# A change to a kernel

A Trainium2 kernel in raw Bass. Each change is traced through the code before it is run; then its result is given, and at the end why.

## The inputs

From the reference program:

~~~python
kernel_name = 'mk_decoder_postln_d1_seqx_r4_cb35d7'
~~~

The reference program's inputs, by name, type and shape:

~~~text
x: float32 [4, 1024, 256]
ctx_1024: float32 [4, 64, 256]
L0_attn_W_in: float32 [512, 256]
L0_attn_conv_w: float32 [256, 1, 5]
L0_attn_conv_b: float32 [256]
L0_attn_a_param: float32 [256]
L0_attn_W_out: float32 [256, 256]
L0_attn_ln_w: float32 [256]
L0_attn_ln_b: float32 [256]
L0_xattn_Wq: float32 [256, 256]
L0_xattn_Wk: float32 [256, 256]
L0_xattn_Wv: float32 [256, 256]
L0_xattn_gru_wih: float32 [768, 256]
L0_xattn_gru_whh: float32 [768, 256]
L0_xattn_gru_bih: float32 [768]
L0_xattn_gru_bhh: float32 [768]
L0_xattn_slot_norm_w: float32 [256]
L0_xattn_input_norm_w: float32 [256]
L0_ffn_gate_w: float32 [8, 256]
L0_ffn_expert_w: float32 [8, 256, 256]
~~~

## The kernel

This version passes the check below. Parts that the changes do not touch are left out, as marked.

~~~python
from contextlib import ExitStack
import concourse.bass as bass
from concourse import mybir
ALU = mybir.AluOpType
ACT = mybir.ActivationFunctionType
F32 = mybir.dt.float32
F32R = mybir.dt.float32r
I32 = mybir.dt.int32
AX_X = mybir.AxisListType.X
P = 128
BANK = 512
EPS_LN = 1e-5
EPS_RMS = 1e-6
EPS_ATTN = 1e-6
B = 4
ITERS = 3
RSQRT_SEED = 0x5F3759DF
PASSES = ((0, 0), (1, 0), (0, 1))
def decoder_layer(nc, x, xT, ctxT, vecs, w_inT, w_outT, wq, wkT, wvT, wihT, whhT, gateT, expertT,
                  lnw, lnb, ident_in, order_in, out, x1_dram):
    TOK, D = x.shape
    M = ctxT.shape[1] // B
    T = TOK // B
    C = D // P
    J = T // BANK
    TJ = BANK // P
    NT = T // P
    G3 = wihT.shape[1]
    E = gateT.shape[1]
# ... lines 30 to 38 left out
    x1_f = x1_dram.rearrange("(p r) d -> p (r d)", p=P).rearrange("p (c b t) -> p c b t", c=C, b=B)
    out_v = out.rearrange("(b t p) d -> p b t d", b=B, p=P)
    xT_v = xT.rearrange("(c p) (b t) -> p c b t", p=P, b=B)
    def chunks(w):
        return w.rearrange("(c p) n -> p c n", p=P)
    root = ExitStack()
    with root:
        def space(stack, side=None):
            def sb(name, shape, dt=F32):
                return stack.enter_context(nc.sbuf_tensor(name, shape, dt, side=side))
            return sb
        def sem(name):
            return root.enter_context(nc.semaphore(name))
        sb = space(root)
        psum = root.enter_context(nc.psum_tensor("psum", [P, 8, BANK], F32))
        slots = [sb("slots_hi", [P, C, B, T], F32R), sb("slots_lo", [P, C, B, T], F32R)]
        full = sb("slots_full", [P, C, B, T])
        gru = sb("gru", [P, 2 * B, BANK])
        vec = sb("vec", [P, C, NV])
        ident = sb("ident", [P, P])
        mean_h = [sb(f"mean_half{h}", [P, P], F32R) for h in range(2)]
        ones_h = sb("ones_halves", [P, P], F32R)
        mean_f = sb("mean_f", [P, P])
# ... lines 62 to 64 left out
        s_hi, s_lo, sq_done, ssum_done = sem("s_hi"), sem("s_lo"), sem("sq_done"), sem("ssum_done")
# ... lines 66 to 131 left out
        fold = [sb2(f"fold{i}", [P, C, B, 2 * M], F32R) for i in range(2)]
# ... lines 133 to 137 left out
        HG = G3 // 2
# ... lines 139 to 148 left out
        GB, VB, OB, TB = 0, 2, 4, 6
# ... lines 150 to 157 left out
        with nc.Block() as block:
# ... lines 159 to 365 left out
            def _(pe):
# ... lines 367 to 400 left out
                def context_square():
# ... lines 402 to 404 left out
                    for c in range(C):
                        last = pe.matmul(psum[:, 0, 0:B * M], mean_f[:], kT[:, c, :], start=c == 0, stop=c == C - 1)
                    last.then_inc(ctx_ms, 1)
                def keys_and_values():
                    pe.wait_ge(ctx_n, C)
                    for banks, w, done in (((1, 2), wk_r, k_mm), ((3, 0), wv_r, v_mm)):
                        for c in range(C):
                            for k in range(C):
                                last = pe.matmul(psum[:, banks[c], 0:B * M], w[:, k, c * P:(c + 1) * P], cx[:, k, :],
                                                 start=k == 0, stop=k == C - 1)
                            last.then_inc(done, 1)
                def folded():
                    pe.wait_ge(k_ev, C)
                    for c in range(C):
                        for k in range(C):
                            last = pe.matmul(psum[:, 1 + c, 0:B * M], wq_r[:, k, c * P:(c + 1) * P], kT[:, k, :],
                                             start=k == 0, stop=k == C - 1)
                        last.then_inc(fold_mm, 1)
                def value_inputs():
# ... lines 424 to 426 left out
                    for b in range(B):
                        for h in range(2):
# ... lines 429 to 432 left out
                            for k in range(C):
                                last = pe.matmul(psum[:, i % 4, 0:HG], vd[:, k, b].rearrange("p h m -> p (h m)"),
# ... lines 435 to 453 left out
            def _(dve):
# ... lines 455 to 512 left out
                def low_parts():
# ... lines 514 to 521 left out
                    for b in range(B):
                        for h in range(2):
                            i = 2 * b + h
                            part = slice(h * HG, (h + 1) * HG)
# ... lines 526 to 528 left out
                def second(b):
                    for j in range(J):
                        if b == B - 1 and j == 1:
                            context_norm()
                        part = res[:, b % 2, tiles(j), :]
# ... lines 534 to 574 left out
        p1.close()
        score_mm, topped, exped, inverted = sem("score_mm"), sem("topped"), sem("exped"), sem("inverted")
        stack_hi, stack_lo, d_mm, d_ln, d_rd = sem("stack_hi"), sem("stack_lo"), sem("d_mm"), sem("d_ln"), sem("d_rd")
        attn_done, at_hi, at_lo = sem("attn_done"), sem("at_hi"), sem("at_lo")
        r_mm, hn_mm, xn_mm, z_mm = sem("r_mm"), sem("hn_mm"), sem("xn_mm"), sem("z_mm")
        r_act, z_act, n_act, t_dve, t2_dve = sem("r_act"), sem("z_act"), sem("n_act"), sem("t_dve"), sem("t2_dve")
# ... lines 581 to 596 stand in the diff
        NB = 2 * J
        def X(u):
            return gru[:, u % 3, :]
        def Z(u):
            return gru[:, 3 + u % 3, :]
        def DF(u):
# ... lines 603 to 608 stand in the diff
            return q // U, (q // C) % J, q % C
        def square_sum(f, m):
            return gru[:, NB * f + m, :] if f < 2 else ssb[:, (NB * f + m) % 2, :]
# ... lines 612 to 617 stand in the diff
                    n = NB * f + m
                    h, j = m // J, m % J
                    pe.wait_ge(ss_lo, n + 1)
                    if m == 0 and f > 0:
                        pe.wait_ge(d_ln, f)
                    for d in range(2):
                        last = pe.matmul(psum[:, S_B + j, :], mean_h[h][:], ssp[d][:, n % 2, :],
                                         start=h == 0 and d == 0, stop=h == 1 and d == 1)
                    last.then_inc(ss_mm, 1)
                def scores(f):
                    pe.wait_ge(s_hi, NB * f + NB)
                    pe.wait_ge(s_lo, NB * f + NB)
                    pe.wait_ge(ss_ln, f + 1)
                    for j in range(J):
                        todo = [(h, c, w, d) for h in range(2) for c in range(C) for w, d in PASSES]
                        for i, (h, c, w, d) in enumerate(todo):
                            b = seq(f, h)
                            last = pe.matmul(psum[:, S_B + j, :], fold[w][:, c, b, :], slots[d][:, c, b, blk(j)],
                                             start=i == 0, stop=i == len(todo) - 1)
                        last.then_inc(score_mm, 1)
                def sums(f):
                    pe.wait_ge(stack_lo, f + 1)
                    for j in range(J):
                        for d in range(2):
                            last = pe.matmul(psum[:, S_B + j, :], ones_h[:], stack[d][:, blk(j)],
                                             start=d == 0, stop=d == 1)
                    last.then_inc(d_mm, 1)
                def unit(k, q, between=None):
# ... lines 646 to 654 left out
                    def run(bank, pairs, start=True, stop=True):
                        for i, (w, d) in enumerate(pairs):
                            last = pe.matmul(psum[:, bank, :], w, d, start=start and i == 0,
# ... lines 658 to 677 left out
                    run(Z_B + u % 2, hidden(1) + update(1)).then_inc(z_mm, 1)
# ... lines 679 to 682 left out
                for m in range(NB):
                    mean_squares(0, m)
                scores(0)
                sums(0)
                mean_squares(1, 0)
                mean_squares(1, 1)
# ... lines 689 to 706 stand in the diff
                    n = NB * f + m
                    act.wait_ge(ssum_done, n + 1)
                    if n > 1:
                        act.wait_ge(ss_mm, n - 1)
                    act.activation(ssp[0][:, n % 2, :], square_sum(f, m), ACT.Copy).then_inc(ss_hi, 1)
                def rms(f):
                    act.wait_ge(ss_mm, NB * f + NB)
                    if f > 0:
                        act.wait_ge(attn_done, f)
                    act.preload_act_table_set("natural_log_exp_and_others")
                    act.activation(pair_banks(inv), psum[:, S_B:S_B + J, :], ACT.Ln,
                                   bias=epsc[:, 0:1]).then_inc(ss_ln, 1)
                    act.wait_ge(ss_ln, f + 1)
                    act.activation(inv[:], inv[:], ACT.Exp, scale=-0.5).then_inc(rstd_done, 1)
                def exponentials(f):
                    act.wait_ge(topped, 2 * f + 2)
                    act.activation(sc[:], sc[:], ACT.Exp, bias=small[:, 1:2],
                                   accum_out=small[:, 2:3]).then_inc(exped, 1)
                def normaliser(f):
                    act.wait_ge(d_mm, f + 1)
                    act.preload_act_table_set("natural_log_exp_and_others")
                    act.activation(pair_banks(inv), psum[:, S_B:S_B + J, :], ACT.Ln,
                                   bias=epsc[:, 1:2]).then_inc(d_ln, 1)
                    act.wait_ge(d_ln, f + 1)
                    act.activation(inv[:], inv[:], ACT.Exp, scale=-1.0).then_inc(d_rd, 1)
                def r_gate(k, q):
                    c, u = q % C, QU * k + q
                    act.wait_ge(r_mm, u + 1)
                    if u > 2:
                        act.wait_ge(s_dve, u - 2)
                    act.activation(X(u), psum[:, R_B + u % 2, :], ACT.Sigmoid,
                                   bias=brz[:, c, 0:1]).then_inc(r_act, 1)
                def n_gate(k, q):
                    c, u = q % C, QU * k + q
                    act.wait_ge(t2_dve, u + 1)
                    act.activation(X(u), X(u), ACT.Tanh, bias=col(c, V_BIH + 2)).then_inc(n_act, 1)
                def z_gate(k, q):
                    c, u = q % C, QU * k + q
                    act.wait_ge(z_mm, u + 1)
                    if u > 2:
                        act.wait_ge(s_dve, u - 2)
                    act.activation(Z(u), psum[:, Z_B + u % 2, :], ACT.Sigmoid,
                                   bias=brz[:, c, 1:2]).then_inc(z_act, 1)
                def squares(k, m):
                    h, j = m // J, m % J
                    act.wait_ge(s_dve, QU * k + C * (m + 1))
                    act.wait_ge(ssum_done, NB * (k + 2) + m)
                    act.activation(sqb[:], full[:, :, seq(k, h), blk(j)], ACT.Square).then_inc(sq_done, 1)
# ... lines 755 to 757 left out
                rms(0)
                ss_high(1, 0)
                ss_high(1, 1)
                exponentials(0)
                normaliser(0)
# ... lines 763 to 770 stand in the diff
                    if prev:
                        squares(k - 1, 3)
                    r_gate(k, 1)
                    if prev:
                        ss_high(k + 1, 3)
# ... lines 776 to 783 stand in the diff
                        squares(k, 0)
                    r_gate(k, 3)
                    if later:
                        ss_high(k + 2, 0)
# ... lines 788 to 795 stand in the diff
                        squares(k, 1)
                    r_gate(k, 5)
                    if later:
                        ss_high(k + 2, 1)
# ... lines 800 to 807 stand in the diff
                        squares(k, 2)
                    r_gate(k, 7)
                    if later:
# ... lines 811 to 816 stand in the diff
                    h, j, c = place(q)
                    u = QU * k + q
                    pool.wait_ge(n_act, u + 1)
                    if u > 1:
                        pool.wait_ge(e_dve, u - 1)
                    pool.tensor_tensor(DF(u), full[:, c, seq(k, h), blk(j)], X(u), ALU.subtract).then_inc(d_pool, 1)
                def add_squares(k, m):
# ... lines 824 to 826 left out
                    pool.wait_ge(ss_lo, n - 1)
                    pool.tensor_tensor(square_sum(f, m), sqb[:, 0, :], sqb[:, 1, :], ALU.add).then_inc(ssum_done, 1)
                def low(k, m, c):
                    h, j = m // J, m % J
                    b = seq(k, h)
                    pool.wait_ge(s_hi, NB * (k + 2) + m + 1)
                    last = pool.tensor_tensor(slots[1][:, c, b, blk(j)], full[:, c, b, blk(j)],
# ... lines 834 to 841 stand in the diff
                        low(k - 1, 3, 0)
                    difference(k, 1)
                    if prev:
                        low(k - 1, 3, 1)
                    for m in range(3):
                        difference(k, 2 * m + 2)
                        if later:
                            add_squares(k, m)
                            low(k, m, 0)
# ... lines 851 to 856 stand in the diff
                    n = NB * f + m
                    dve.wait_ge(ss_hi, n + 1)
                    dve.tensor_tensor(ssp[1][:, n % 2, :], square_sum(f, m), ssp[0][:, n % 2, :].bitcast(F32),
                                      ALU.subtract).then_inc(ss_lo, 1)
                def tops(f):
                    dve.wait_ge(rstd_done, f + 1)
                    dve.wait_ge(score_mm, J * f + J)
                    dve.tensor_tensor_reduce(pair_banks(sc), psum[:, S_B:S_B + J, :], pair_banks(inv), scale=1.0,
                                             scalar=-3.0e38, op0=ALU.mult, op1=ALU.max,
                                             accum_out=small[:, 0:1]).then_inc(topped, 1)
                    dve.wait_ge(topped, 2 * f + 1)
                    dve.tensor_scalar(small[:, 1:2], small[:, 0:1], -1.0, None, ALU.mult).then_inc(topped, 1)
                def weights(f):
                    dve.wait_ge(exped, f + 1)
                    dve.reciprocal(small[:, 3:4], small[:, 2:3]).then_inc(inverted, 1)
                    dve.wait_ge(inverted, f + 1)
                    dve.tensor_scalar(stack[0][:], sc[:], small[:, 3:4], None, ALU.mult).then_inc(stack_hi, 1)
                    dve.wait_ge(stack_hi, f + 1)
                    dve.scalar_tensor_tensor(out=stack[1][:], in0=sc[:], scalar=small[:, 3:4],
                                             in1=stack[0][:].bitcast(F32), op0=ALU.mult,
                                             op1=ALU.subtract).then_inc(stack_lo, 1)
                def attention(f):
# ... lines 879 to 892 left out
                def candidate(k, q):
                    c, u = q % C, QU * k + q
                    dve.wait_ge(r_act, u + 1)
                    dve.wait_ge(hn_mm, u + 1)
                    dve.scalar_tensor_tensor(out=X(u), in0=psum[:, HN_B, :], scalar=col(c, V_BHH + 2), in1=X(u),
                                             op0=ALU.add, op1=ALU.mult).then_inc(t_dve, 1)
                    dve.wait_ge(t_dve, u + 1)
                    dve.wait_ge(xn_mm, u + 1)
                    dve.tensor_tensor(X(u), psum[:, XN_B, :], X(u), ALU.add).then_inc(t2_dve, 1)
# ... lines 902 to 909 left out
                def high(k, m):
                    h, j = m // J, m % J
                    dve.wait_ge(s_dve, QU * k + C * (m + 1))
                    dve.tensor_copy(slots[0][:, :, seq(k, h), blk(j)],
                                    full[:, :, seq(k, h), blk(j)]).then_inc(s_hi, 1)
# ... lines 915 to 918 left out
                tops(0)
                weights(0)
                attention(0)
                ss_low(1, 2)
                ss_low(1, 3)
                def settle(k, q):
# ... lines 925 to 932 stand in the diff
                    candidate(k, 1)
                    settle(k, 0)
                    if prev:
# ... lines 936 to 950 stand in the diff
                    if later:
# ... lines 952 to 988 stand in the diff
        rt = sb5("route_tmp", [P, TJ, E])
        mx = sb5("mx", [P, 2, TJ])
        epsv = sb5("eps_var", [P, 2, TJ])
        yg = sb5("y_group", [P, 2, TJ, D])
        og = sb5("out_group", [P, 2, TJ, D])
        st3 = sb5("st3", [P, TJ, 6])
# ... lines 995 to 1028 stand in the diff
                    sp.dma_start(out_v[:, b, j * TJ:(j + 1) * TJ], og[:, i % 2]).then_inc(out_saved[i % 2], 16)
                for r in range(2):
# ... lines 1031 to 1061 stand in the diff
            @block.scalar
            def _(act):
# ... lines 1064 to 1081 stand in the diff
                    act.wait_ge(ln_done, i + 1)
                    act.activation(rs3[:, i % 2, :], rs3[:, i % 2, :], ACT.Exp, scale=-0.5).then_inc(rs_done, 1)
                def normalise(i):
                    act.wait_ge(nm_done, i + 1)
                    if i > 1:
                        act.wait_ge(out_saved[i % 2], 16 * (i // 2))
                    for t in range(TJ):
# ... lines 1089 to 1101 stand in the diff
                    if i + 1 < NB3:
                        copy_stats(i + 1)
                    if i > 0:
                        normalise(i - 1)
                    if i + 2 < NB3:
                        prepare(i + 2)
                    inverse(i)
# ... lines 1109 to 1130 stand in the diff
                    if i > 1:
                        pe.wait_ge(routed, i - 1)
                    for t in range(TJ):
                        last = pe.transpose(psum[:, SC_B + i % 2, t * NS:(t + 1) * NS],
# ... lines 1135 to 1142 stand in the diff
                            pe.wait_ge(ew_lo, p + 1)
                        else:
# ... lines 1145 to 1164 stand in the diff
                    if i + 1 < NB3:
                        scores(i + 1)
                    expert(i, 1)
                    if i + 1 < NB3:
                        stat_transpose(i + 1)
                    expert(i, 2)
# ... lines 1171 to 1185 stand in the diff
                    rows = psum[:, SC_B + i % 2, 0:TJ * NS].rearrange("p (t n) -> p t n", n=NS)
                    scores = rows[:, :, 0:E]
                    def each(a):
                        return a.rearrange("p (t n) -> p t n", n=1).broadcast_to([P, TJ, E])
                    ranks = order[:].rearrange("p (t n) -> p t n", t=1).broadcast_to([P, TJ, E])
                    dve.wait_ge(stat_T, i + 1)
# ... lines 1192 to 1201 left out
                def combine(i, t):
# ... lines 1203 to 1206 left out
                    for e in range(E):
# ... lines 1208 to 1210 left out
                        part = psum[:, EB + e // 2, (e % 2) * D:(e % 2 + 1) * D]
                        pick = sel[:, i % 2, t, e:e + 1]
                        if e:
                            dve.scalar_tensor_tensor(out=y, in0=part, scalar=pick, in1=y, op0=ALU.mult,
                                                     op1=ALU.add).then_inc(acc, 1)
                        else:
                            dve.tensor_scalar(y, part, pick, None, ALU.mult).then_inc(acc, 1)
                    dve.wait_ge(acc, E * (n + 1))
                    dve.bn_stats(st3[:, t, :], y).then_inc(bn_done, 1)
                def variance(i):
                    dve.wait_ge(bn_done, TJ * (i + 1))
                    for t in range(TJ):
                        dve.bn_aggr(mv3[:, i % 2, t, :], st3[:, t, :]).then_inc(agg, 1)
                    dve.wait_ge(agg, TJ * (i + 1))
                    dve.tensor_tensor(mv3[:, i % 2, :, 1], mv3[:, i % 2, :, 1], epsv[:, i % 2, :],
                                      ALU.add).then_inc(var_done, 1)
                def offset(i):
# ... lines 1228 to 1253 stand in the diff
                        combine(i, t)
                        if t == 0 and i > 0:
                            offset(i - 1)
                        if t == 2 and i + 1 < NB3:
                            choose(i + 1)
# ... lines 1259 to 1264 stand in the diff
           L0_attn_ln_b, L0_xattn_Wq, L0_xattn_Wk, L0_xattn_Wv, L0_xattn_gru_wih, L0_xattn_gru_whh,
           L0_xattn_gru_bih, L0_xattn_gru_bhh, L0_xattn_slot_norm_w, L0_xattn_input_norm_w, L0_ffn_gate_w,
           L0_ffn_expert_w):
# ... lines 1268 to 1303 left out
~~~

## The check

Each version is built for the chip and then run in the instruction-level simulator with its race detector on. The run must end, and the outputs must be finite and agree with the reference within bounds. A version can fail by a data race, a semaphore race, a deadlock, NaN or inf, wrong values, a read of memory that it has not written, or a refusal by the build. The simulator fills memory that was never written with NaN and refuses most reads of bytes that still belong to an earlier tile.

## Change 1, to the kernel above

~~~diff
--- before.py
+++ after.py
@@ -581,16 +581,37 @@
         d_pool, e_dve, s_dve = sem("d_pool"), sem("e_dve"), sem("s_dve")
         ss_hi, ss_lo, ss_mm, ss_ln, rstd_done = (
             sem("ss_hi"), sem("ss_lo"), sem("ss_mm"), sem("ss_ln"), sem("rstd_done"))
+        x1_first = [sem(f"x1_first_{r}") for r in range(2)]
+        x1_in3 = [sem(f"x1_in3_{r}") for r in range(4)]
+        ew_in = [sem(f"ew_in_{q}") for q in range(4)]
+        gw_in, g_zero, g_set, g_mean, g_cent = sem("gw_in"), sem("g_zero"), sem("g_set"), sem("g_mean"), sem("g_cent")
+        g_hi, g_lo = sem("g_hi"), sem("g_lo")
+        ew_id, ew_mean, ew_cent, ew_hi, ew_lo = (
+            sem("ew_id"), sem("ew_mean"), sem("ew_cent"), sem("ew_hi"), sem("ew_lo"))
+        w_add, w_hi, w_lo, w_sq, w_ss = sem("w_add"), sem("w_hi"), sem("w_lo"), sem("w_sq"), sem("w_ss")
+        stat_mm, stat_cp, stat_T, route, routed = (
+            sem("stat_mm"), sem("stat_cp"), sem("stat_T"), sem("route"), sem("routed"))
+        e_mm, acc, bn_done, var_done, ln_done, rs_done = (
+            sem("e_mm"), sem("acc"), sem("bn_done"), sem("var_done"), sem("ln_done"), sem("rs_done"))
+        agg, nm_done, out_ready = sem("agg"), sem("nm_done"), sem("out_ready")
+        out_saved = [sem(f"out_saved_{r}") for r in range(2)]
+        place = ExitStack()
+        sb0 = space(place)
+        wsq = sb0("w_squares", [P, C, BANK])
+        wss = sb0("w_square_sum", [P, 2, BANK])
+        place.close()
         tmp = ExitStack()
         sb4 = space(tmp)
+        ssp = [sb4(f"ss_part{i}", [P, 2, BANK], F32R) for i in range(2)]
         inv = sb4("inv", [P, T])
         sc = sb4("sc", [P, T])
         stack = [sb4(f"stack{i}", [P, T], F32R) for i in range(2)]
         at = [sb4(f"at{i}", [P, T], F32R) for i in range(3)]
-        ssp = [sb4(f"ss_part{i}", [P, 2, BANK], F32R) for i in range(2)]
         ssb = sb4("ss_block", [P, 2, BANK])
         sqb = sb4("sq_block", [P, C, BANK])
         small = sb4("small", [P, 4])
+        sq_w = sb4("sq_w", [P, P])
+        gw_raw = sb4("w_gate_raw", [P, C, E])
         R_B, Z_B, HN_B, XN_B, S_B = 0, 2, 4, 5, 6
         PAIRS = ITERS * 2
         QU = 2 * U
@@ -603,6 +624,21 @@
             return gru[:, 6 + u % 2, :]
         def blk(j):
             return slice(j * BANK, (j + 1) * BANK)
+        LAST = PAIRS - 1
+        EP = E * D // BANK
+        NB3 = J * B
+        ew = [slots[i][:, :, 0:2, :].rearrange("p c b t -> p c (b t)") for i in range(2)]
+        gw = [fold[i][:, :, 0, :] for i in range(2)]
+        raws = [a[:].rearrange("p (c n) -> p c n", c=C) for a in (inv, sc)]
+        firsts = [sqb[:], ssb[:]]
+        def block_of(i):
+            return i // J, blk(i % J)
+        def piece(q):
+            return slice(q * BANK, (q + 1) * BANK)
+        def parts(i, d):
+            if i == 0:
+                return pair_banks(stack[d])
+            return slots[d][:, :, 2 + (i - 1) // 2 % 2, blk((i - 1) % 2)]
         def seq(k, h):
             return 2 * (k % 2) + h
         def place(q):
@@ -612,6 +648,23 @@
         def pair_banks(t):
             return t[:].rearrange("p (j n) -> p j n", j=J)
         with nc.Block() as block:
+            @block.sync
+            def _(sp):
+                def load_w(q):
+                    sp.dma_start(raws[q % 2], chunks(expertT)[:, :, piece(q)]).then_inc(ew_in[q], 16)
+                sp.dma_start(gw_raw[:], chunks(gateT)).then_inc(gw_in, 16)
+                sp.wait_ge(ssum_done, NB * PAIRS)
+                sp.wait_ge(ss_hi, NB * PAIRS)
+                sp.wait_ge(ss_lo, NB * PAIRS)
+                for i in range(2):
+                    b, cols = block_of(i)
+                    sp.dma_start(firsts[i], x1_f[:, :, b, cols]).then_inc(x1_first[i], 16)
+                sp.wait_ge(at_lo, 2 * PAIRS)
+                load_w(0)
+                load_w(1)
+                for q in range(2, 4):
+                    sp.wait_ge(ew_lo, q - 1)
+                    load_w(q)
             @block.tensor
             def _(pe):
                 def mean_squares(f, m):
@@ -689,18 +742,56 @@
                 def first_squares(f):
                     mean_squares(f, 0)
                     mean_squares(f, 1)
-                for k in range(PAIRS):
-                    more, later = k + 1 < PAIRS, k + 2 < PAIRS
+                def weight_mean(q):
+                    pe.wait_ge(ew_id, C * (q + 1))
+                    if q > 1:
+                        pe.wait_ge(ew_cent, q - 1)
+                        pe.wait_ge(g_cent, 1)
+                    for c in range(C):
+                        last = pe.matmul(psum[:, S_B + q % 2, :], mean_f[:], raws[q % 2][:, c, :],
+                                         start=c == 0, stop=c == C - 1)
+                    last.then_inc(ew_mean, 1)
+                def gate_mean():
+                    pe.wait_ge(gw_in, 16)
+                    pe.wait_ge(ew_cent, 2)
+                    for c in range(C):
+                        last = pe.matmul(psum[:, S_B, 0:E], mean_f[:], gw_raw[:, c, :], start=c == 0, stop=c == C - 1)
+                    last.then_inc(g_mean, 1)
+                def first_scores():
+                    pe.wait_ge(g_lo, 1)
+                    pe.wait_ge(g_set, 1)
+                    pe.wait_ge(ew_cent, 4)
+                    pe.wait_ge(w_lo, 1)
+                    todo = [(gw[w][:, c, :], parts(0, d)[:, c, :]) for c in range(C) for w, d in PASSES]
+                    for n, (w, d) in enumerate(todo):
+                        pe.matmul(psum[:, S_B + 1, :], w, d, start=n == 0, stop=False)
+                    pe.wait_ge(w_ss, 1)
+                    pe.matmul(psum[:, S_B + 1, :], sq_w[:], wss[:, 0, :], start=False, stop=True).then_inc(stat_mm, 1)
+                for k in range(LAST):
+                    later = k + 2 < PAIRS
                     unit(k, 0)
-                    unit(k, 1, {"XN": lambda: mean_squares(k + 1, 2)} if more else None)
-                    unit(k, 2, {"R": lambda: mean_squares(k + 1, 3)} if more else None)
-                    if more:
-                        scores(k + 1)
+                    unit(k, 1, {"XN": lambda: mean_squares(k + 1, 2)})
+                    unit(k, 2, {"R": lambda: mean_squares(k + 1, 3)})
+                    scores(k + 1)
                     unit(k, 3)
                     unit(k, 4)
-                    unit(k, 5, {"XN": lambda: sums(k + 1)} if more else None)
+                    unit(k, 5, {"XN": lambda: sums(k + 1)})
                     unit(k, 6)
                     unit(k, 7, {"R": lambda: first_squares(k + 2)} if later else None)
+                unit(LAST, 0)
+                unit(LAST, 1)
+                pe.wait_ge(d_ln, PAIRS)
+                weight_mean(0)
+                weight_mean(1)
+                unit(LAST, 2)
+                unit(LAST, 3)
+                gate_mean()
+                unit(LAST, 4)
+                unit(LAST, 5, {"XN": lambda: weight_mean(2)})
+                unit(LAST, 6)
+                weight_mean(3)
+                unit(LAST, 7)
+                first_scores()
             @block.scalar
             def _(act):
                 def ss_high(f, m):
@@ -763,8 +854,20 @@
                 ss_high(1, 2)
                 ss_high(1, 3)
                 act.wait_ge(ss_lo, 2 * NB)
-                for k in range(PAIRS):
-                    more, later, prev = k + 1 < PAIRS, k + 2 < PAIRS, 0 < k < PAIRS - 1
+                def weights_hi(q):
+                    act.wait_ge(ew_cent, q + 1)
+                    act.activation(ew[0][:, :, piece(q)], raws[q % 2], ACT.Copy).then_inc(ew_hi, 1)
+                def gate_hi():
+                    act.wait_ge(g_cent, 1)
+                    act.wait_ge(g_zero, 1)
+                    act.activation(gw[0][:, :, 0:E], gw_raw[:], ACT.Copy).then_inc(g_hi, 1)
+                def first_block():
+                    b, cols = block_of(0)
+                    act.wait_ge(w_add, 1)
+                    act.activation(parts(0, 0), full[:, :, b, cols], ACT.Copy).then_inc(w_hi, 1)
+                    act.activation(wsq[:], full[:, :, b, cols], ACT.Square).then_inc(w_sq, 1)
+                for k in range(LAST):
+                    later, prev = k + 2 < PAIRS, k > 0
                     r_gate(k, 0)
                     n_gate(k, 0)
                     z_gate(k, 0)
@@ -776,8 +879,7 @@
                     n_gate(k, 1)
                     z_gate(k, 1)
                     r_gate(k, 2)
-                    if more:
-                        rms(k + 1)
+                    rms(k + 1)
                     n_gate(k, 2)
                     z_gate(k, 2)
                     if later:
@@ -788,8 +890,7 @@
                     n_gate(k, 3)
                     z_gate(k, 3)
                     r_gate(k, 4)
-                    if more:
-                        exponentials(k + 1)
+                    exponentials(k + 1)
                     n_gate(k, 4)
                     z_gate(k, 4)
                     if later:
@@ -800,8 +901,7 @@
                     n_gate(k, 5)
                     z_gate(k, 5)
                     r_gate(k, 6)
-                    if more:
-                        normaliser(k + 1)
+                    normaliser(k + 1)
                     n_gate(k, 6)
                     z_gate(k, 6)
                     if later:
@@ -811,6 +911,23 @@
                         ss_high(k + 2, 2)
                     n_gate(k, 7)
                     z_gate(k, 7)
+                for q in range(QU):
+                    r_gate(LAST, q)
+                    if q == 3:
+                        act.wait_ge(z_mm, QU * LAST)
+                        weights_hi(0)
+                    if q == 4:
+                        weights_hi(1)
+                    if q == 5:
+                        gate_hi()
+                        act.wait_ge(d_mm, PAIRS)
+                        act.wait_ge(ss_mm, NB * PAIRS)
+                        first_block()
+                    if q == 7:
+                        weights_hi(2)
+                    n_gate(LAST, q)
+                    z_gate(LAST, q)
+                weights_hi(3)
             @block.gpsimd
             def _(pool):
                 def difference(k, q):
@@ -834,8 +951,32 @@
                                               slots[0][:, c, b, blk(j)].bitcast(F32), ALU.subtract)
                     if c == C - 1:
                         last.then_inc(s_lo, 1)
-                for k in range(PAIRS):
-                    later, prev = k + 2 < PAIRS, 0 < k < PAIRS - 1
+                def add_ident(q):
+                    pool.wait_ge(ew_in[q], 16)
+                    for c in range(C):
+                        part = raws[q % 2][:, c, :].rearrange("p (e d) -> p e d", d=D)[:, :, c * P:(c + 1) * P]
+                        eye = ident[:].rearrange("p (a n) -> p a n", a=1).broadcast_to([P, 2, P])
+                        pool.tensor_tensor(part, part, eye, ALU.add).then_inc(ew_id, 1)
+                def weights_lo(q):
+                    pool.wait_ge(ew_hi, q + 1)
+                    pool.tensor_tensor(ew[1][:, :, piece(q)], raws[q % 2],
+                                       ew[0][:, :, piece(q)].bitcast(F32), ALU.subtract).then_inc(ew_lo, 1)
+                def add_x1(i):
+                    b, cols = block_of(i)
+                    pool.wait_ge(x1_first[i], 16)
+                    pool.wait_ge(s_dve, QU * (LAST - 1) + C * (i + 1))
+                    pool.tensor_tensor(full[:, :, b, cols], full[:, :, b, cols], firsts[i],
+                                       ALU.add).then_inc(w_add, 1)
+                def first_low():
+                    b, cols = block_of(0)
+                    pool.wait_ge(w_hi, 1)
+                    pool.tensor_tensor(parts(0, 1), full[:, :, b, cols], parts(0, 0).bitcast(F32),
+                                       ALU.subtract).then_inc(w_lo, 1)
+                def first_square_sum():
+                    pool.wait_ge(w_sq, 1)
+                    pool.tensor_tensor(wss[:, 0, :], wsq[:, 0, :], wsq[:, 1, :], ALU.add).then_inc(w_ss, 1)
+                for k in range(LAST):
+                    later, prev = k + 2 < PAIRS, k > 0
                     difference(k, 0)
                     if prev:
                         add_squares(k - 1, 3)
@@ -851,6 +992,26 @@
                         difference(k, 2 * m + 3)
                         if later:
                             low(k, m, 1)
+                difference(LAST, 0)
+                add_ident(0)
+                difference(LAST, 1)
+                add_ident(1)
+                difference(LAST, 2)
+                add_x1(0)
+                difference(LAST, 3)
+                weights_lo(0)
+                difference(LAST, 4)
+                add_ident(2)
+                weights_lo(1)
+                difference(LAST, 5)
+                first_low()
+                difference(LAST, 6)
+                add_ident(3)
+                first_square_sum()
+                difference(LAST, 7)
+                weights_lo(2)
+                weights_lo(3)
+                add_x1(1)
             @block.vector
             def _(dve):
                 def ss_low(f, m):
@@ -925,8 +1086,28 @@
                     mix(k, q)
                     if q % C == C - 1 and k + 2 < PAIRS:
                         high(k, q // C)
-                for k in range(PAIRS):
-                    more, later, prev = k + 1 < PAIRS, k + 2 < PAIRS, 0 < k < PAIRS - 1
+                def clear_gate():
+                    dve.wait_ge(score_mm, J * PAIRS)
+                    for i in range(2):
+                        dve.memset(gw[i].bitcast(F32), 0.0)
+                    dve.memset(sq_w[:], 0.0).then_inc(g_zero, 1)
+                    dve.wait_ge(g_zero, 1)
+                    dve.memset(gw[0][:, :, E:E + 1].bitcast(F32), 1.0 / D)
+                    dve.memset(sq_w[:, E + 1:E + 2], 1.0 / D).then_inc(g_set, 1)
+                def centre(q):
+                    dve.wait_ge(ew_mean, q + 1)
+                    mean = psum[:, S_B + q % 2, :].rearrange("p (a n) -> p a n", a=1).broadcast_to([P, C, BANK])
+                    dve.tensor_tensor(raws[q % 2], raws[q % 2], mean, ALU.subtract).then_inc(ew_cent, 1)
+                def gate_centre():
+                    dve.wait_ge(g_mean, 1)
+                    gm = psum[:, S_B, 0:E].rearrange("p (a n) -> p a n", a=1).broadcast_to([P, C, E])
+                    dve.tensor_tensor(gw_raw[:], gw_raw[:], gm, ALU.subtract).then_inc(g_cent, 1)
+                def gate_low():
+                    dve.wait_ge(g_hi, 1)
+                    dve.tensor_tensor(gw[1][:, :, 0:E], gw_raw[:], gw[0][:, :, 0:E].bitcast(F32),
+                                      ALU.subtract).then_inc(g_lo, 1)
+                for k in range(LAST):
+                    later, prev = k + 2 < PAIRS, k > 0
                     candidate(k, 0)
                     if k > 0:
                         settle(k - 1, QU - 1)
@@ -936,15 +1117,13 @@
                         ss_low(k + 1, 3)
                     candidate(k, 2)
                     settle(k, 1)
-                    if more:
-                        tops(k + 1)
+                    tops(k + 1)
                     candidate(k, 3)
                     settle(k, 2)
                     if later:
                         ss_low(k + 2, 0)
                     candidate(k, 4)
-                    if more:
-                        weights(k + 1)
+                    weights(k + 1)
                     settle(k, 3)
                     candidate(k, 5)
                     settle(k, 4)
@@ -952,37 +1131,29 @@
                         ss_low(k + 2, 1)
                     candidate(k, 6)
                     settle(k, 5)
-                    if more:
-                        attention(k + 1)
+                    attention(k + 1)
                     candidate(k, 7)
                     settle(k, 6)
                     if later:
                         ss_low(k + 2, 2)
-                settle(PAIRS - 1, QU - 1)
-        tmp.close()
+                candidate(LAST, 0)
+                settle(LAST - 1, QU - 1)
+                clear_gate()
+                for q in range(1, QU):
+                    candidate(LAST, q)
+                    settle(LAST, q - 1)
+                    if q in (2, 3):
+                        centre(q - 2)
+                    if q == 4:
+                        gate_centre()
+                    if q == 6:
+                        gate_low()
+                        centre(2)
+                settle(LAST, QU - 1)
+                centre(3)
         p2.close()
-        x1_in3 = [sem(f"x1_in3_{r}") for r in range(4)]
-        ew_in = [sem(f"ew_in_{q}") for q in range(4)]
-        gw_in, g_zero, g_set, g_mean, g_cent = sem("gw_in"), sem("g_zero"), sem("g_set"), sem("g_mean"), sem("g_cent")
-        g_hi, g_lo = sem("g_hi"), sem("g_lo")
-        ew_id, ew_mean, ew_cent, ew_hi, ew_lo = (
-            sem("ew_id"), sem("ew_mean"), sem("ew_cent"), sem("ew_hi"), sem("ew_lo"))
-        w_add, w_hi, w_lo, w_sq, w_ss = sem("w_add"), sem("w_hi"), sem("w_lo"), sem("w_sq"), sem("w_ss")
-        stat_mm, stat_cp, stat_T, route, routed = (
-            sem("stat_mm"), sem("stat_cp"), sem("stat_T"), sem("route"), sem("routed"))
-        e_mm, acc, bn_done, var_done, ln_done, rs_done = (
-            sem("e_mm"), sem("acc"), sem("bn_done"), sem("var_done"), sem("ln_done"), sem("rs_done"))
-        agg, nm_done, out_ready = sem("agg"), sem("nm_done"), sem("out_ready")
-        out_saved = [sem(f"out_saved_{r}") for r in range(2)]
         p3 = ExitStack()
-        sb5 = space(p3)
-        ew = [sb5(f"w_expert{i}", [P, C, E * D], F32R) for i in range(2)]
-        ew_raw = sb5("w_expert_raw", [P, C, E * D])
-        gw = [sb5(f"w_gate{i}", [P, C, P], F32R) for i in range(2)]
-        gw_raw = sb5("w_gate_raw", [P, C, E])
-        sq_w = sb5("sq_w", [P, P])
-        wsq = sb5("w_squares", [P, C, BANK])
-        wss = sb5("w_square_sum", [P, 2, BANK])
+        sb5 = space(p3, "right")
         NS = 16
         stat = sb5("stat_rows", [NS, 2, BANK])
         sel = sb5("sel", [P, 2, TJ, E])
@@ -995,34 +1166,20 @@
         mv3 = sb5("mv3", [P, 2, TJ, 2])
         rs3 = sb5("rs3", [P, 2, TJ])
         nm3 = sb5("nm3", [P, 2, TJ])
-        EP = E * D // BANK
-        NB3 = J * B
         ST_B, SC_B, EB = 0, 2, 4
         x1b = gru[:].rearrange("p (r c) n -> p r c n", c=C)
-        def block_of(i):
-            return i // J, blk(i % J)
-        def piece(q):
-            return slice(q * BANK, (q + 1) * BANK)
+        def stat_bank(i):
+            return ST_B + i % 2 if i else S_B + 1
         with nc.Block() as block:
             @block.sync
             def _(sp):
-                def load_w(q):
-                    sp.dma_start(ew_raw[:, :, piece(q)], chunks(expertT)[:, :, piece(q)]).then_inc(ew_in[q], 16)
                 def load_x1(i):
                     b, cols = block_of(i)
-                    sp.dma_start(x1b[:, i % 4], x1_f[:, :, b, cols]).then_inc(x1_in3[i % 4], 16)
-                load_w(0)
-                load_x1(0)
-                load_w(1)
-                sp.dma_start(gw_raw[:], chunks(gateT)).then_inc(gw_in, 16)
-                load_w(2)
-                load_w(3)
-                for i in range(1, 4):
+                    sp.dma_start(x1b[:, (i - 2) % 4], x1_f[:, :, b, cols]).then_inc(x1_in3[(i - 2) % 4], 16)
+                for i in range(2, NB3):
+                    if i >= 6:
+                        sp.wait_ge(w_add, i - 3)
                     load_x1(i)
-                for i in range(NB3):
-                    if i + 4 < NB3:
-                        sp.wait_ge(w_add, i + 1)
-                        load_x1(i + 4)
                 for i in range(NB3):
                     b, j = i // J, i % J
                     sp.wait_ge(out_ready, TJ * (i + 1))
@@ -1031,31 +1188,21 @@
                     sp.wait_ge(out_saved[r], 16 * NB3 // 2)
             @block.gpsimd
             def _(pool):
-                def add_ident(q):
-                    pool.wait_ge(ew_in[q], 16)
-                    for c in range(C):
-                        part = ew_raw[:, c, piece(q)].rearrange("p (e d) -> p e d", d=D)[:, :, c * P:(c + 1) * P]
-                        eye = ident[:].rearrange("p (a n) -> p a n", a=1).broadcast_to([P, 2, P])
-                        pool.tensor_tensor(part, part, eye, ALU.add).then_inc(ew_id, 1)
                 def add_x1(i):
                     b, cols = block_of(i)
-                    pool.wait_ge(x1_in3[i % 4], 16 * (i // 4 + 1))
-                    pool.tensor_tensor(full[:, :, b, cols], full[:, :, b, cols], x1b[:, i % 4],
+                    pool.wait_ge(x1_in3[(i - 2) % 4], 16 * ((i - 2) // 4 + 1))
+                    pool.tensor_tensor(full[:, :, b, cols], full[:, :, b, cols], x1b[:, (i - 2) % 4],
                                        ALU.add).then_inc(w_add, 1)
                 def low(i):
                     b, cols = block_of(i)
                     pool.wait_ge(w_hi, i + 1)
-                    pool.tensor_tensor(slots[1][:, :, b, cols], full[:, :, b, cols],
-                                       slots[0][:, :, b, cols].bitcast(F32), ALU.subtract).then_inc(w_lo, 1)
+                    pool.tensor_tensor(parts(i, 1), full[:, :, b, cols], parts(i, 0).bitcast(F32),
+                                       ALU.subtract).then_inc(w_lo, 1)
                     pool.wait_ge(w_sq, i + 1)
                     if i > 1:
                         pool.wait_ge(stat_mm, i - 1)
                     pool.tensor_tensor(wss[:, i % 2, :], wsq[:, 0, :], wsq[:, 1, :], ALU.add).then_inc(w_ss, 1)
-                add_ident(0)
-                add_x1(0)
-                for q in range(1, 4):
-                    add_ident(q)
-                for i in range(NB3):
+                for i in range(1, NB3):
                     low(i)
                     if i + 1 < NB3:
                         add_x1(i + 1)
@@ -1064,18 +1211,16 @@
                 def prepare(i):
                     b, cols = block_of(i)
                     act.wait_ge(w_add, i + 1)
-                    act.activation(slots[0][:, :, b, cols], full[:, :, b, cols], ACT.Copy).then_inc(w_hi, 1)
-                    if i > 0:
-                        act.wait_ge(w_ss, i)
+                    if i > 4:
+                        act.wait_ge(e_mm, EP * TJ * (i - 3))
+                    act.activation(parts(i, 0), full[:, :, b, cols], ACT.Copy).then_inc(w_hi, 1)
+                    act.wait_ge(w_ss, i)
                     act.activation(wsq[:], full[:, :, b, cols], ACT.Square).then_inc(w_sq, 1)
-                def weights_hi(q):
-                    act.wait_ge(ew_cent, q + 1)
-                    act.activation(ew[0][:, :, piece(q)], ew_raw[:, :, piece(q)], ACT.Copy).then_inc(ew_hi, 1)
                 def copy_stats(i):
                     act.wait_ge(stat_mm, i + 1)
                     if i > 1:
                         act.wait_ge(stat_T, i - 1)
-                    act.activation(stat[:, i % 2, :], psum[0:NS, ST_B + i % 2, :], ACT.Copy).then_inc(stat_cp, 1)
+                    act.activation(stat[:, i % 2, :], psum[0:NS, stat_bank(i), :], ACT.Copy).then_inc(stat_cp, 1)
                 def inverse(i):
                     act.wait_ge(var_done, i + 1)
                     act.activation(rs3[:, i % 2, :], mv3[:, i % 2, :, 1], ACT.Ln).then_inc(ln_done, 1)
@@ -1089,13 +1234,6 @@
                         act.activation(og[:, i % 2, t, :], yg[:, i % 2, t, :], ACT.Identity,
                                        bias=nm3[:, i % 2, t:t + 1], scale=rs3[:, i % 2, t:t + 1]).then_inc(out_ready, 1)
                 act.preload_act_table_set("natural_log_exp_and_others")
-                prepare(0)
-                weights_hi(0)
-                act.wait_ge(g_cent, 1)
-                act.wait_ge(g_zero, 1)
-                act.activation(gw[0][:, :, 0:E], gw_raw[:], ACT.Copy).then_inc(g_hi, 1)
-                for q in range(1, 4):
-                    weights_hi(q)
                 copy_stats(0)
                 prepare(1)
                 for i in range(NB3):
@@ -1109,22 +1247,15 @@
                 normalise(NB3 - 1)
             @block.tensor
             def _(pe):
-                def weight_mean(q):
-                    pe.wait_ge(ew_id, C * (q + 1))
-                    for c in range(C):
-                        last = pe.matmul(psum[:, EB + q, :], mean_f[:], ew_raw[:, c, piece(q)],
-                                         start=c == 0, stop=c == C - 1)
-                    last.then_inc(ew_mean, 1)
                 def scores(i):
-                    b, cols = block_of(i)
                     pe.wait_ge(w_lo, i + 1)
                     pe.wait_ge(w_ss, i + 1)
-                    if i > 1:
+                    if i > 2:
                         pe.wait_ge(stat_cp, i - 1)
-                    todo = [(gw[w][:, c, :], slots[d][:, c, b, cols]) for c in range(C) for w, d in PASSES]
+                    todo = [(gw[w][:, c, :], parts(i, d)[:, c, :]) for c in range(C) for w, d in PASSES]
                     for n, (w, d) in enumerate(todo):
-                        pe.matmul(psum[:, ST_B + i % 2, :], w, d, start=n == 0, stop=False)
-                    pe.matmul(psum[:, ST_B + i % 2, :], sq_w[:], wss[:, i % 2, :],
+                        pe.matmul(psum[:, stat_bank(i), :], w, d, start=n == 0, stop=False)
+                    pe.matmul(psum[:, stat_bank(i), :], sq_w[:], wss[:, i % 2, :],
                               start=False, stop=True).then_inc(stat_mm, 1)
                 def stat_transpose(i):
                     pe.wait_ge(stat_cp, i + 1)
@@ -1135,8 +1266,7 @@
                                             stat[:, i % 2, t * P:(t + 1) * P], ident[0:NS, 0:NS])
                     last.then_inc(stat_T, 1)
                 def expert(i, t):
-                    b = i // J
-                    cols = slice((i % J) * BANK + t * P, (i % J) * BANK + (t + 1) * P)
+                    cols = slice(t * P, (t + 1) * P)
                     n = TJ * i + t
                     for p in range(EP):
                         if n == 0:
@@ -1145,20 +1275,9 @@
                             pe.wait_ge(acc, E * (n - 1) + 2 * p + 2)
                         todo = [(c, w, d) for c in range(C) for w, d in PASSES]
                         for m, (c, w, d) in enumerate(todo):
-                            last = pe.matmul(psum[:, EB + p, :], slots[d][:, c, b, cols],
+                            last = pe.matmul(psum[:, EB + p, :], parts(i, d)[:, c, cols],
                                              ew[w][:, c, piece(p)], start=m == 0, stop=m == len(todo) - 1)
                         last.then_inc(e_mm, 1)
-                weight_mean(0)
-                weight_mean(1)
-                pe.wait_ge(gw_in, 16)
-                for c in range(C):
-                    last = pe.matmul(psum[:, SC_B, 0:E], mean_f[:], gw_raw[:, c, :], start=c == 0, stop=c == C - 1)
-                last.then_inc(g_mean, 1)
-                weight_mean(2)
-                weight_mean(3)
-                pe.wait_ge(g_lo, 1)
-                pe.wait_ge(g_set, 1)
-                scores(0)
                 stat_transpose(0)
                 for i in range(NB3):
                     expert(i, 0)
@@ -1171,15 +1290,6 @@
                     expert(i, 3)
             @block.vector
             def _(dve):
-                def centre(q):
-                    dve.wait_ge(ew_mean, q + 1)
-                    mean = psum[:, EB + q, :].rearrange("p (a n) -> p a n", a=1).broadcast_to([P, C, BANK])
-                    dve.tensor_tensor(ew_raw[:, :, piece(q)], ew_raw[:, :, piece(q)], mean,
-                                      ALU.subtract).then_inc(ew_cent, 1)
-                def weights_lo(q):
-                    dve.wait_ge(ew_hi, q + 1)
-                    dve.tensor_tensor(ew[1][:, :, piece(q)], ew_raw[:, :, piece(q)],
-                                      ew[0][:, :, piece(q)].bitcast(F32), ALU.subtract).then_inc(ew_lo, 1)
                 def choose(i):
                     link = Chain(dve, route, 8 * i)
                     v, s, r = mx[:, 0, :], sel[:, i % 2], rt
@@ -1228,26 +1338,6 @@
                     dve.wait_ge(rs_done, i + 1)
                     dve.scalar_tensor_tensor(out=nm3[:, i % 2, :], in0=mv3[:, i % 2, :, 0], scalar=-1.0,
                                              in1=rs3[:, i % 2, :], op0=ALU.mult, op1=ALU.mult).then_inc(nm_done, 1)
-                for i in range(2):
-                    last = dve.memset(gw[i][:].bitcast(F32), 0.0)
-                last = dve.memset(sq_w[:], 0.0)
-                last.then_inc(g_zero, 1)
-                dve.wait_ge(g_zero, 1)
-                dve.memset(gw[0][:, :, E:E + 1].bitcast(F32), 1.0 / D)
-                dve.memset(sq_w[:, E + 1:E + 2], 1.0 / D).then_inc(g_set, 1)
-                centre(0)
-                centre(1)
-                weights_lo(0)
-                dve.wait_ge(g_mean, 1)
-                gm = psum[:, SC_B, 0:E].rearrange("p (a n) -> p a n", a=1).broadcast_to([P, C, E])
-                dve.tensor_tensor(gw_raw[:], gw_raw[:], gm, ALU.subtract).then_inc(g_cent, 1)
-                centre(2)
-                centre(3)
-                dve.wait_ge(g_hi, 1)
-                dve.tensor_tensor(gw[1][:, :, 0:E], gw_raw[:], gw[0][:, :, 0:E].bitcast(F32),
-                                  ALU.subtract).then_inc(g_lo, 1)
-                for q in range(1, 4):
-                    weights_lo(q)
                 choose(0)
                 for i in range(NB3):
                     for t in range(TJ):
@@ -1259,6 +1349,7 @@
                     variance(i)
                 offset(NB3 - 1)
         p3.close()
+        tmp.close()
 _NAMES = ['x', 'xT', 'ctxT', 'vecs', 'w_inT', 'w_outT', 'wq', 'wkT', 'wvT', 'wihT', 'whhT', 'gateT', 'expertT',
           'lnw', 'lnb', 'ident', 'order']
 def kernel(x, ctx_1024, L0_attn_W_in, L0_attn_conv_w, L0_attn_conv_b, L0_attn_a_param, L0_attn_W_out, L0_attn_ln_w,
~~~

### Trace

1. Hunks in order.
 - Semaphores move ahead of block 2, and `x1_first` is new. `wsq`/`wss` are allocated in `place` and freed at once. `ssp` moves to the head of `tmp`; `sq_w` and `gw_raw` join `tmp`.
 - Views: `ew` over `slots` batches 0 and 1, `gw` over `fold`, `raws` over `inv`/`sc`, `firsts` over `sqb`/`ssb`, `parts` over `stack` or `slots` batches 2 and 3.
 - Block 2 gains a sync queue. PE gains `weight_mean`, `gate_mean` and `first_scores` on banks 6 and 7. ACT, Pool and DVE peel the last round (LAST = 5).
 - `tmp.close()` moves to the end, and `p3` goes to side "right".
 - Block 3 loses weight preparation and uses `parts`, `stat_bank`, and x1 loads from block 2 on.

2. Constants: C=2, B=4, J=2, BANK=512, T=1024, QU=8, NB=4, PAIRS=6. `raws` splits 1024 into 2×512. With D=256, E·D = 2048 for `ew` (2 batches × 1024), so E=8 and EP=4. The expression `(b t)` merges contiguously.

3. Is the name `place` broken by two uses? The ExitStack is closed before `def place(q)` rebinds the name, and `difference` calls the function later. No conflict.

4. `wsq` is 2·512·4 = 4096 B and `wss` is 4096 B. `ssp` is two tiles of 4096 B, allocated next from the same point. So `wsq` lies on `ssp[0]` and `wss` on `ssp[1]`. `first_block` follows `act.wait_ge(ss_mm, NB * PAIRS)` (24), after the last matmul reading `ssp`; DVE's `ss_low` precedes each of those. Pool writes `wss` after `w_sq`. Both are written before they are read, and `tmp` stays open through block 3.

5. `firsts`: sync waits for `ssum_done`, `ss_hi` and `ss_lo` at 24. Squares for f=2..5 come from k-2, and the fourth part of f=5 is made at k=4, so 24 is reached before LAST. Readers of `sqb` and `ssb` are then finished.

6. `raws`: `sp.wait_ge(at_lo, 2 * PAIRS)` guards the first loads. The body of `attention` is left out, so its increments cannot be counted. Pieces 2 and 3 load after `ew_lo` 1 and 2; `weights_lo(q)` is the last reader of its half. `ew_in[q]` is one semaphore per DMA.

7. Last round, PE against the rest. After unit 1 PE waits `d_ln` 6, met by `normaliser(5)`. `weight_mean(0)` needs `ew_id` 2 and `weight_mean(1)` needs 4. Pool gives these after differences 0 and 1, which need only units 0 and 1. No cycle there.

8. ACT at q=3 waits `ew_cent` 1 after `r_gate(3)`. DVE issues `centre(0)` after candidate 2 and settle 1, which need nothing later from ACT. At q=4, `ew_cent` 2 follows candidate 3 and settle 2; `r_act` for 3 is already given. `gate_mean` waits the same 2 before unit 4, and `centre(1)` does not need unit 4.

9. `weight_mean(2)` inside unit 5: `ew_id` 6 needs `add_ident(2)`, behind difference 4. Its load needs `ew_lo` 1, issued behind difference 3. `g_cent` comes at DVE q=4, needing unit 4 and settle 3. All precede unit 5. Bank 6 passes from `centre(0)` to the gate mean to `weight_mean(2)`, closed by `ew_cent` and `g_cent`.

10. `weight_mean(3)` after unit 6: `ew_id` 8 needs difference 6 and load 3, the latter behind `weights_lo(1)`, which Pool issued after `add_ident(2)`. Bank 7 was released by `pe.wait_ge(ew_cent, q - 1)` at 2. ACT at q=7 waits `ew_cent` 3, from `centre(2)` at DVE q=6. ACT's q=5 waits for `g_cent`, `w_add` 1 and `d_mm` 6 are already satisfiable, so DVE's `gate_low` at q=6 closes.

11. Does `ew` overwrite live slots? Round 4 uses batches 0 and 1, round 5 uses 2 and 3. `act.wait_ge(z_mm, QU * LAST)` (40) covers all matmuls of round 4, and Trainium skill, "TensorE: Matmul & The Clock Gate", states that matmuls complete in program order. `high` last runs at k=3, on batches 2 and 3. `ew[1]` follows `ew_hi`.

12. `full` block 0: `add_x1(0)` waits `s_dve` 34, both mixes of its block in round 4; block 1 waits 36. Pool's own differences are earlier. `stack` is rewritten after `d_mm` 6, after `sums(5)`.

13. `gw` over `fold`: `clear_gate` waits `score_mm` 12, the last `scores`. ACT fills 0:E after `g_zero`; `gate_low` after `g_hi`. `first_scores` waits `g_lo`, `g_set`, `ew_cent` 4, `w_lo` and `w_ss`. Bank 7 was last read by `centre(3)`, covered by `ew_cent` 4.

14. Does `gw` survive into block 3? `fold` is allocated by `sb2`, whose stack is in lines left out. `p2.close()` precedes the "right" allocations: `stat` 4096, `yg` and `og` 8192 each, under 22 KiB in all. If `fold` belonged to `p2` on the right and lay in its first bytes, `stat` would overwrite gate weights before `scores(1)`. Neither owner, side nor position is printed, so this stays open.

15. Block 3, bank 7: `expert(0,0)` writes EB+3 = 7 while `stat_bank(0)` is 7. PE first runs `stat_transpose(0)`, which waits `stat_cp` 1, after ACT has copied the bank. Closed.

16. Statistics banks: block 1 in bank 1, block 2 in bank 0, both first uses. Block 3 waits `stat_cp` 2, the copy of block 1. `wss` for i waits `stat_mm` i-1, the score of i-2.

17. `parts`: blocks 1..4 take four places, block 5 reuses block 1's. `act.wait_ge(e_mm, EP * TJ * (i - 3))` is 32 at i=5, the experts of blocks 0 and 1; 48 at 6; 64 at 7. `prepare(5)` is issued at i=3, before `inverse(3)`, and needs no later result.

18. x1 loads: blocks 2..5 fill four slots; block 6 waits `w_add` 3 (block 2 consumed), block 7 waits 4. Semaphore targets are 16, then 32, on the same slot. `w_add` and `w_hi` carry 2 and 1 from block 2, matching `prepare(1)` and `low(1)`.

19. Legality: every new Pool operand is SBUF. "PSUM — Partial Sum Buffer" allows VectorE one PSUM input; `centre` and `gate_centre` take one each. A full space sum cannot be formed.

20. Weighing: all printed orders close. The riskiest new access is the read of `gw` in `fold` in block 3, after `p2.close()`, and no printed line places those bytes. Next is bank 7, closed by `pe.wait_ge(stat_cp, i + 1)`. The forecast is a pass, with wrong values from overlaid gate weights as the main alternative.

Verdict before the run: it passes the check (chance of passing: 62 in 100).

### Result

The version read memory that it had not written, or went out of bounds.

~~~text
RuntimeError: Attempt to read data for sbuf tensor fold1 (id: 38) accessed memory that's potentially conflicting with
  - out_group (line 48, 
~~~

## Trying a fix

Step 14 found it: `fold1`, id 38, holds `gw[1]`, read after `p2.close()`; `out_group` is `og`, whose entry starts "line 48," and is cut. Moving only `og` leaves `fold0` unplaced. Both gate tiles need kept bytes: `sqb`, dead once `add_x1(0)` has read it, supplies them.

~~~diff
--- before.py
+++ after.py
@@ -600,8 +600,10 @@
         wsq = sb0("w_squares", [P, C, BANK])
         wss = sb0("w_square_sum", [P, 2, BANK])
+        gw = [sb0(f"w_gate{i}", [P, C, P], F32R)[:] for i in range(2)]
         place.close()
         tmp = ExitStack()
         sb4 = space(tmp)
         ssp = [sb4(f"ss_part{i}", [P, 2, BANK], F32R) for i in range(2)]
+        sqb = sb4("sq_block", [P, C, BANK])
         inv = sb4("inv", [P, T])
         sc = sb4("sc", [P, T])
@@ -609,5 +611,4 @@
         at = [sb4(f"at{i}", [P, T], F32R) for i in range(3)]
         ssb = sb4("ss_block", [P, 2, BANK])
-        sqb = sb4("sq_block", [P, C, BANK])
         small = sb4("small", [P, 4])
         sq_w = sb4("sq_w", [P, P])
@@ -629,5 +630,4 @@
         NB3 = J * B
         ew = [slots[i][:, :, 0:2, :].rearrange("p c b t -> p c (b t)") for i in range(2)]
-        gw = [fold[i][:, :, 0, :] for i in range(2)]
         raws = [a[:].rearrange("p (c n) -> p c n", c=C) for a in (inv, sc)]
         firsts = [sqb[:], ssb[:]]
@@ -1088,5 +1088,5 @@
                         high(k, q // C)
                 def clear_gate():
-                    dve.wait_ge(score_mm, J * PAIRS)
+                    dve.wait_ge(w_add, 1)
                     for i in range(2):
                         dve.memset(gw[i].bitcast(F32), 0.0)
@@ -1139,5 +1139,4 @@
                 candidate(LAST, 0)
                 settle(LAST - 1, QU - 1)
-                clear_gate()
                 for q in range(1, QU):
                     candidate(LAST, q)
@@ -1146,4 +1145,5 @@
                         centre(q - 2)
                     if q == 4:
+                        clear_gate()
                         gate_centre()
                     if q == 6:
~~~

The gate tiles take 2048 of `sqb`'s 4096 bytes, after `wsq` and `wss` on `ssp`, and `tmp` stays open. No space is added. `clear_gate` waits `w_add` 1; at q=4 `settle(LAST, 3)` already needs `difference(LAST, 3)`, which Pool issues after `add_x1(0)`, so no cycle forms. ACT takes `g_zero` at q=5. The main remaining risk is a second fault in block 3 hidden by the first. Chance of passing: 77 in 100.

The patched version passed the check.

The run confirms that `gw` outlives block 2 and that the later `clear_gate` raises no race or deadlock in the simulator (not run on a chip). The patch cures the fault. It gives up clearing the gate tiles early, which now waits for `add_x1(0)`. That `settle(LAST, 3)` needs `difference(LAST, 3)` rests on left-out lines. The move of `sqb` and the new place of `clear_gate` were not tested alone.

## Why change 1 failed

The deciding rule is the check's: most reads through one tile may not touch bytes that another tile has taken over. A closed stack alone is not refused: `wsq`, `wss` and the patched `gw` are all read after `place.close()`, once they have been written over the dead tiles on their bytes. Before the change `sb5` gave `gw` its own bytes in `p3`.

A chip would be harmed too, given the overlap. ACT issues `normalise(0)` and `normalise(1)` before `prepare(4)`, and `scores(4)` waits for that block's `w_lo`. Both halves of `og` have been written by then, so the gate weights that lie under it are lost (not run).

The trace in hindsight. Step 14 asked the right question, "Does `gw` survive into block 3?", and left it open. Step 20 named it the riskiest access, yet forecast a pass. The print narrows the owner. Root tiles use `sb`, `tmp` uses `sb4` and `p3` uses `sb5`. `fold` comes from `sb2`, and `scores` still reads it in block 2, after `p1.close()`, which points to `p2`. Closing `p2` while `tmp` is open, and then allocating with `space(p3, "right")`, suggests that `p3` reuses the side that `p2` gave up.

Step 14 gave `stat` as the overlapping tile only on a condition that it left open; the printed part of the message names another tile of `p3`. The fallback in step 20, wrong values, was not how the check fails: the read itself is refused first. Step 13 checked that the old readers of `fold` had finished, not that its allocation outlived the new ones. Step 4 had asked that of `wsq` and `wss`, and found that `tmp` stays open; the patched version puts `gw` under the same cover.

To carry over. When a change replaces a fresh tile with a view of an older one, find the stack that owns the older tile and compare its `close()` with the view's last read. If the close comes first, find which later tiles get those bytes and whether any of them is used while the view is still read; semaphores on the old readers do not answer that. Helper names and the order of closes can show the owner even when its definition is left out.
